# Transformer block: normalisation, masked attention, shared and routed top-2 experts

A Trainium2 kernel in raw Bass, and a series of changes to it. Each change is traced through the code, then its result is given.

The 2048 tokens pass in `NC` = 4 chunks of 512 through layer norm on VectorE, transposes and projections on TensorE into the PSUM tensor `ps`, and copies on ScalarE. The parts of q and k go to `q_scr` and `k_scr`, and SP loads them group by group into the two slots of `qst` and `kst`; a flag chooses between one softmax shift taken from a bound on the norms and a shift stored per row. For each of `NG` = 16 groups TensorE computes scores into three buffers of two PSUM banks, ScalarE takes exponentials, VectorE and GpSimd do the merging and masking, and the accumulators stand in banks 6 and 7. Output projection, shared experts and top-2 routed experts follow. Each engine runs its own program, and only semaphores order one engine against another.

## The inputs

The reference program's inputs, by name, type and shape:

~~~text
L0_attn_x: float32 [2, 1024, 256]
L0_attn_wq: float32 [256, 256]
L0_attn_wk: float32 [256, 64]
L0_attn_wv: float32 [256, 64]
L0_attn_wo: float32 [256, 256]
L0_ffn_w_router: float32 [8, 256]
L0_ffn_wg: float32 [8, 640, 256]
L0_ffn_wu: float32 [8, 640, 256]
L0_ffn_wd: float32 [8, 256, 640]
L0_ffn_sg: float32 [2, 640, 256]
L0_ffn_su: float32 [2, 640, 256]
L0_ffn_sd: float32 [2, 256, 640]
~~~

## The kernel

This version passes the check below. Parts that the changes do not touch are left out, as marked.

~~~python
from contextlib import ExitStack
import numpy as np
import concourse.bass as bass
from concourse import mybir
P = 128
B, L, D = 2, 1024, 256
T = B * L
NT = T // P
H, KV, HD = 32, 8, 8
REP = H // KV
BAND = 128
E, TOPK, I, NSH = 8, 2, 640, 2
KD = D // P
KI = I // P
NC = 4
CT = T // NC
TPC = CT // P
NG = B * KV
EPS = 1e-5
MASKED = -10000000000.0
LEAST = -88.7
SCALE = 1.0 / float(np.sqrt(np.float32(HD)))
BOUNDED = 40.0
ROUNDING = 1.02
PARTS = 3
ROWS = PARTS * PARTS * HD
SHIFT_ROWS = 2
PARTNERS = (3, 2, 2)
PAIR_ROWS = HD * sum(PARTNERS)
HALF = P // 2
assert PAIR_ROWS + SHIFT_ROWS <= HALF
NTILE = TOPK * T // P + E
NSLOT = NTILE * P
BLOCKS, BW = KD + 1, 2 * I
assert KI * D == BW
WSLOTS = 4
PRODUCTS = ((0, 0), (0, 1), (1, 0))
ALU = mybir.AluOpType
ACT = mybir.ActivationFunctionType
AX = mybir.AxisListType.X
# ... lines 41 to 46 left out
QC, KT = L // 512, L // P
FIRST = 1
QP, QW = L // (2 * P), 2 * P
RING = 12
BUFS = 3
LAG = 3
def slot_of(e):
    return (e + 2) % WSLOTS
def tiles_of(a):
    masked = [2 * a, 2 * a - 1 if a else 2, 2 * a + 1]
    return masked + [kt for kt in range(KT) if kt not in masked]
UNIT = [(a, kt) for a in range(QP) for kt in tiles_of(a)]
UNITS = len(UNIT)
def source_of(a):
    return a * KT
def below_of(a):
    return a * KT + 1
def own_of(a):
    return a * KT + 2
SOURCES = [source_of(a) for a in range(1, QP)]
EXP_NO = {k: i for i, k in enumerate(k for k in range(UNITS) if k not in SOURCES)}
NEXP = len(EXP_NO)
MERGE_NO = {own_of(0): 0}
for _a in range(1, QP):
    MERGE_NO[below_of(_a)], MERGE_NO[own_of(_a)] = 2 * _a - 1, 2 * _a
NMERGE = len(MERGE_NO)
# ... lines 73 to 80 left out
BUF = buffers()
SLOT = [k % RING for k in range(UNITS)]
# ... lines 83 to 104 left out
VALUE_NO, VALUES_AT = value_order()
MASK_OPS = 3 + 4 * (QP - 1)
def masks_before(k):
    a, kt = UNIT[k]
    m = 3 + 4 * (a - 1)
    if a == 0:
        return {0: 2, 1: 3}.get(kt)
    return {below_of(a): m + 2, source_of(a): m + 3, own_of(a): m + 4}.get(k)
def build(nc, x, wq, wk, wv, wo, wr, wexp, wsh, out):
    q_scr = nc.dram_tensor("q_scr", [PARTS, NG, HD, REP * L], BF16).ap()
    k_scr = nc.dram_tensor("k_scr", [PARTS, NG * HD, L], BF16).ap()
    shift_scr = nc.dram_tensor("shift_scr", [NG, SHIFT_ROWS, REP * KT, P], BF16).ap()
    w_scr = nc.dram_tensor("w_scr", [E * BLOCKS, P, 2, BW], F32).ap()
    o_scr = nc.dram_tensor("o_scr", [QC, NG, REP, 2 * HD, CT], F32).ap()
    xn_scr = nc.dram_tensor("xn_scr", [T + P, D], F32).ap()
    ctx = ExitStack()
    with ctx:
        def sb(name, shape, dt=F32):
            return ctx.enter_context(nc.sbuf_tensor(name, shape, dt))[tuple(slice(None) for _ in shape)]
        def sem(name):
            return ctx.enter_context(nc.semaphore(name))
# ... lines 126 to 162 left out
        WEXP = BLOCKS * BW
        WSLOT = 2 * WEXP
        ARENA = 29952
        fence = sb("fence", [P, 2 * WSLOT + ARENA])
        start = nc.sbuf_base - 4 * (2 * WSLOT + ARENA)
        def at(name, shape, dt, word):
            return nc.alloc_sbuf_tensor_at(name, shape, dt, offset=start + 4 * word)[tuple(slice(None) for _ in shape)]
# ... lines 170 to 172 left out
        HR = 3
# ... lines 174 to 178 left out
        def carve(n):
            a = arena[:, top[0]:top[0] + n]
            top[0] += n
            assert top[0] <= ARENA, top[0]
            return a
# ... lines 184 to 250 left out
        ps = ctx.enter_context(nc.psum_tensor("ps", [P, 8, 512], F32))[:, :, :]
# ... lines 252 to 270 left out
        c_xlo, s_hi, s_split, e_xlo, e_hThi, r_pos, r_pos_hot, r_place = (sem(n) for n in (
            "c_xlo", "s_hi", "s_split", "e_xlo", "e_hThi", "r_pos", "r_pos_hot", "r_place"))
        s_gu, s_act, s_hid, s_down, s_out = (sem(n) for n in ("s_gu", "s_act", "s_hid", "s_down", "s_out"))
        e_in = [sem("e_in0"), sem("e_in1")]
        e_tx, e_xT, e_gu, e_act, e_hid, e_th, e_hT, e_mm, e_y = (sem(n) for n in (
            "e_tx", "e_xT", "e_gu", "e_act", "e_hid", "e_th", "e_hT", "e_mm", "e_y"))
        row_out = [sem(f"row_out{c}") for c in range(NC)]
        e_added = [sem("e_added0"), sem("e_added1")]
        y_free, now_ix = sem("y_free"), sem("now_ix")
        shift_low, shift_high = sem("shift_low"), sem("shift_high")
        apart = sem("apart")
        ln_var, ln_sd = sem("ln_var"), sem("ln_sd")
        first_const, zero_ready, ident_ready = sem("first_const"), sem("zero_ready"), sem("ident_ready")
        x_in = [sem(f"x_in{c}") for c in range(NC)]
        a_sq, a_norm, u_norm, u_top, u_root, u_row, u_bias, u_flag = (sem(n) for n in (
            "a_sq", "a_norm", "u_norm", "u_top", "u_root", "u_row", "u_bias", "u_flag"))
        u_shift, u_step, a_normax = sem("u_shift"), sem("u_step"), sem("a_normax")
        band_ready = sem("band_ready")
        N_FIRST = 4
        N_CONST = 13
        A_LN = 2 * TPC + 1 + TPC - 1
        A_DVE = A_LN
        C_DVE = 4 + TPC + 2 * TPC + 1 + TPC - 1
        QK_STORE = 16 * 3
        STACK_IN = 16 * 2 * PARTS
        PAIR_IN = 2 * (STACK_IN + 16)
        block = ctx.enter_context(nc.Block())
        def wait_apart(eng, what, value):
            eng.wait_ge(what, value)
            eng.sem_inc(apart, 1)
        def layernorm(eng, src, dst, base, n0, xn_done, round_):
            n = n0
            for t in range(TPC):
                nc.vector.bn_stats(stats[:, t, :], src(t)).then_inc(dve_step, 1)
                n += 1
            for t in range(TPC):
                wait_apart(eng, dve_step, base + n0 + t + 1)
                nc.vector.bn_aggr(meanvar[:, t, :], stats[:, t, :]).then_inc(dve_step, 1)
                n += 1
# ... lines 310 to 323 left out
        LEAST_PAIRS = TOPK * T // P // 2
# ... lines 325 to 341 left out
        def _(sp):
            def load_rows(eng, t0, t1, c):
                eng.dma_start(xres[:, t0:t1, :], x[t0 * P:t1 * P, :].rearrange("(t p) d -> p t d", p=P)) \
                    .then_inc(x_in[c], 16)
            load_rows(sp, 0, TPC // 2, 0)
            for one in (*qk_stored, m_scores, shift_stored, *o_stored, c_proj, c_kept, m_shift, s_hid, s_out, e_xT,
# ... lines 348 to 364 left out
            def load_stack(n, s):
                for half in range(2):
                    x0, r0 = half * (REP // 2 * L), half * HALF + SHIFT_ROWS
                    for r, m in enumerate(PARTNERS):
                        sp.dma_start(qst[r0:r0 + m * HD, s, :, :],
                                     q_scr[0:m, ds(n, 1), :, x0:x0 + REP // 2 * L].rearrange("a o d x -> (o d) a x")) \
                            .then_inc(st_in[s], 16)
                        sp.dma_start(kst[r0:r0 + m * HD, s, :],
                                     k_scr[r, ds(n * HD, HD), :].unsqueeze(1).to_broadcast([HD, m, L])) \
                            .then_inc(st_in[s], 16)
                        r0 += m * HD
            for c in range(NC - 1):
                store_parts(sp, c)
                if c == QC - 1:
                    for n in range(QC):
                        sp.wait_ge(qk_stored[n], QK_STORE + FIRST)
                    sp.wait_ge(const, N_CONST)
                    for n in range(2):
                        load_stack(n, n)
            sp.wait_ge(shift_stored, 32 + FIRST)
            def load_shift(n, s):
                for half in range(2):
                    r0, n0 = half * HALF, half * (REP // 2 * KT)
                    sp.dma_start(qst[r0:r0 + SHIFT_ROWS, s, :, :],
                                 shift_scr[ds(n, 1), :, n0:n0 + REP // 2 * KT, :]
                                 .rearrange("o a (h t) q -> (o a) h (t q)", h=REP // 2)).then_inc(st_in[s], 16)
            sp.wait_ge(u_flag, 1)
            with sp.If(sp.value_load(flag[0:1, 0:1], min_val=0, max_val=1) > 0):
                for qc in range(QC):
                    sp.wait_ge(qk_stored[qc], B * QK_STORE + FIRST)
                with sp.Fori(0, NG) as n:
                    sp.wait_ge(m_scores, n * (REP * KT) + FIRST)
                    load_all_products(n)
                    sp.wait_ge(m_shift, n + 1 + FIRST)
                    sp.dma_start(shift_scr[ds(n, 1)].rearrange("o a r q -> r (o a) q"), shift[0:REP * KT, :, :]) \
                        .then_inc(shift_stored, 16)
                sp.wait_ge(shift_stored, 32 + 16 * NG + FIRST)
                sp.wait_ge(m_scores, NG * REP * KT + FIRST)
                sp.wait_ge(shift_low, 2)
                sp.wait_ge(shift_high, 2)
                load_shift(0, 0)
                load_shift(1, 1)
            with sp.Else():
                for s in range(2):
                    sp.wait_ge(shift_low, s + 1)
                    sp.wait_ge(shift_high, s + 1)
                    sp.sem_inc(st_in[s], 32)
                sp.wait_ge(u_bias, 1)
                sp.dma_start(shift_scr[:, 0].rearrange("n r q -> n (r q)").rearrange("n (y x) -> n y x", x=512),
                             shift_fill).then_inc(shift_stored, 16)
                sp.wait_ge(shift_stored, 48 + FIRST)
            def load_pair(n, s):
                load_stack(n, s)
                load_shift(n, s)
            def store_acc(n, qc):
                sp.wait_ge(acc_free, n * QC + (2 + qc + 1))
                for h in range(REP):
                    sp.dma_start(o_scr[qc, ds(n, 1), h, :, :].rearrange("o r t -> (o r) t"),
                                 osb[32 * h:32 * h + 2 * HD, qc, :]).then_inc(o_stored[qc], 16)
            def load_raw(n, blocks, first):
                for p in range(2):
                    sp.wait_ge(w_split, n * 2 + (p + 1))
                    sp.dma_start(raw[:, p, :], blocks[ds(n * 2 + (p - first), 1)].rearrange("o p n -> (o p) n")) \
                        .then_inc(w_raw[p], 16)
            def store_split(n):
                for p in range(2):
                    sp.wait_ge(w_split, n * 2 + (p + 3))
                    sp.dma_start(w_scr[ds(n * 2 + p, 1)].rearrange("o p w n -> (o p) (w n)"),
                                 w_staged[:, p].rearrange("p w n -> p (w n)").bitcast(F32)).then_inc(w_stored[p], 16)
            SPLIT_PAIRS = E * BLOCKS // 2
            def load_next(n):
                if isinstance(n, int) and n >= SPLIT_PAIRS:
                    load_raw(n, wsh, E * BLOCKS)
                else:
                    load_raw(n, wexp, 0)
# ... lines 440 to 453 left out
            LOOPED = SPLIT_PAIRS // 2 - 1
# ... lines 455 to 487 left out
            def store_rows(c):
                sp.wait_ge(s_out, c * TPC + TPC + FIRST)
                sp.dma_start(out[c * CT:(c + 1) * CT, :].rearrange("(t p) d -> p t d", p=P),
                             xres[:, c * TPC:(c + 1) * TPC, :]).then_inc(row_out[c], 16)
            for c in range(NC - 1):
                store_rows(c)
# ... lines 494 to 511 left out
        def _(pool):
            n = [0]
            def step(ins):
                n[0] += 1
                ins.then_inc(pool_step, 1)
                pool.wait_ge(pool_step, n[0])
            step(nc.gpsimd.memset(ident[:, :], 0.0))
            nc.gpsimd.affine_select(out=ident[:, :], in_=ident[:, :], compare_op=ALU.not_equal, fill=1.0, base=0,
                                    pattern=[[-1, P]], channel_multiplier=1).then_inc(ident_ready, 1)
            nc.gpsimd.memset(zero[:, :], 0.0).then_inc(zero_ready, 1)
            pool.wait_ge(zero_ready, 1)
            for p, rows in enumerate((xn_scr, out)):
                pool.dma_start(rows[T:T + P, :], zero).then_inc(e_added[p], 16)
            step(nc.gpsimd.memset(headsum[:, :, :], 1.0))
            for w, rows in enumerate((REP * HD, HD)):
                step(nc.gpsimd.affine_select(out=headsum[:, w, :], in_=headsum[:, w, :], compare_op=ALU.is_ge, fill=0.0,
                                             base=0, pattern=[[-rows, 32]], channel_multiplier=1))
                nc.gpsimd.affine_select(out=headsum[:, w, :], in_=headsum[:, w, :], compare_op=ALU.is_ge, fill=0.0,
                                        base=rows - 1, pattern=[[rows, 32]], channel_multiplier=-1) \
                    .then_inc(first_const, 1)
            nc.gpsimd.memset(ones_row[:, :], 1.0).then_inc(const, 1)
            step(nc.gpsimd.memset(before[:, :], 1.0))
            nc.gpsimd.affine_select(out=before[:, :], in_=before[:, :], compare_op=ALU.is_gt, fill=0.0, base=0,
                                    pattern=[[1, P]], channel_multiplier=-1).then_inc(const, 1)
            nc.gpsimd.memset(onesb[:, :], 1.0).then_inc(const, 1)
            nc.gpsimd.iota(steps[:, :], [[1, NTILE]], base=0, channel_multiplier=0,
                           allow_small_or_imprecise_dtypes=True).then_inc(const, 1)
            nc.gpsimd.memset(tile_first[:, :], 1.0).then_inc(const, 1)
            nc.gpsimd.iota(adds_before[:, :].rearrange("p (i a) -> p i a", a=2), [[16, NTILE // 2], [16, 2]], base=0,
                           channel_multiplier=0, allow_small_or_imprecise_dtypes=True).then_inc(const, 1)
            nc.gpsimd.iota(row_no[:, :], [[0, NTILE]], base=0, channel_multiplier=1,
                           allow_small_or_imprecise_dtypes=True).then_inc(const, 1)
            nc.gpsimd.iota(column[:, :], [[1, P]], base=0, channel_multiplier=0,
                           allow_small_or_imprecise_dtypes=True).then_inc(const, 1)
            nc.gpsimd.iota(token_less_T[:, :], [[P, NT]], base=-T, channel_multiplier=1,
                           allow_small_or_imprecise_dtypes=True).then_inc(const, 1)
            nc.gpsimd.iota(tile_starts[:, :], [[P, NTILE + 1]], base=0, channel_multiplier=0,
                           allow_small_or_imprecise_dtypes=True).then_inc(const, 1)
            for p in range(2):
                pool.wait_ge(e_added[p], 16)
            nc.gpsimd.iota(prio[:, :, :], [[0, NT], [-1, E]], base=E, channel_multiplier=0,
                           allow_small_or_imprecise_dtypes=True).then_inc(const, 1)
            pool.wait_ge(a_xn, 2)
            step(nc.gpsimd.memset(vaug[:, :, :, :], 0.0))
            nc.gpsimd.memset(vaug[:, :, :, HD:2 * HD], 1.0).then_inc(first_const, 1)
            wide = (2 * KT - 1) * P
            step(nc.gpsimd.memset(bandmask[:, :], MASKED))
            step(nc.gpsimd.affine_select(out=bandmask[:, :], in_=bandmask[:, :], compare_op=ALU.is_gt, fill=0.0,
                                         base=(KT - 1) * P, pattern=[[-1, wide]], channel_multiplier=1))
            nc.gpsimd.affine_select(out=bandmask[:, :], in_=bandmask[:, :], compare_op=ALU.is_ge, fill=0.0,
                                    base=BAND - (KT - 1) * P, pattern=[[1, wide]], channel_multiplier=-1) \
                .then_inc(band_ready, 1)
            for keep, own in ((keep_own, True), (keep_below, False)):
                step(nc.gpsimd.memset(keep[:, :], 1.0))
                nc.gpsimd.affine_select(out=keep[:, :], in_=keep[:, :], compare_op=ALU.is_ge if own else ALU.is_gt, fill=0.0,
                                        base=0, pattern=[[-1 if own else 1, P]], channel_multiplier=1 if own else -1) \
                    .then_inc(keep_ready, 1)
            def keep_part(dst, src, own):
                nc.gpsimd.affine_select(
                    out=dst, in_=src, compare_op=ALU.is_ge if own else ALU.is_gt, fill=0.0, base=0,
                    pattern=[[0, REP], [-1 if own else 1, P]], channel_multiplier=1 if own else -1).then_inc(masked, 1)
            def exp_done(n, k):
                wait_apart(pool, s_free, n * NEXP + (BUFS + EXP_NO[k] + 1))
            def mask_pair(n, a):
                left, right = slice(0, P), slice(P, QW)
# ... lines 577 to 580 left out
                else:
                    below = prob[:, SLOT[below_of(a)]]
                    back, v = tenant_before(source_of(a), SLOT)
                    pool.wait_ge(p_free, n * UNITS + (UNITS * (1 - back) + VALUE_NO[v] + 1))
                    exp_done(n, below_of(a))
                    keep_part(both[:, :, left], below[:, :, left], True)
                    wait_apart(pool, masked, n * MASK_OPS + (3 + 4 * (a - 1) + 1))
                    keep_part(below[:, :, left], below[:, :, left], False)
                exp_done(n, own_of(a))
                keep_part(both[:, :, right], own[:, :, right], False)
                wait_apart(pool, masked, n * MASK_OPS + (3 + 4 * (a - 1) + 3 if a else 2))
                keep_part(own[:, :, right], own[:, :, right], True)
            with pool.Fori(0, NG) as n_:
                for a in range(QP):
                    mask_pair(n_, a)
            def stage(dst, src, n):
                nc.gpsimd.tensor_copy(dst, src).then_inc(now_ix, 1)
                wait_apart(pool, now_ix, n)
            def gather(j, p, n):
                need = pool.value_load(tile_need[0:1, ds(j, 1)], min_val=1, max_val=E)
                wait_apart(pool, w_ready, need)
                stage(now_from[:, p:p + 1], slot_from[:, ds(j, 1)], n)
                nc.gpsimd.indirect_dma_start(
                    out=xsb[:, p, :], out_offset=None, in_=xn_scr,
                    in_offset=bass.IndirectOffsetOnAxis(ap=now_from[:, p:p + 1].bitcast(U32), axis=0)).then_inc(e_in[p], 16)
            def add(j, i, p, n):
                pool.wait_ge(e_y, j + 1 + FIRST)
                stage(now_to[:, p:p + 1], slot_to[:, ds(j, 1)], n)
                after = pool.value_load(tile_after[0:1, ds(j, 1)], min_val=16, max_val=16 * (NTILE // 2 + 1))
                wait_apart(pool, e_added[1 - p], after)
                nc.gpsimd.indirect_dma_start(
                    out=out, in_=ysb[:, p, :], in_offset=None, compute_op=ALU.add,
                    out_offset=bass.IndirectOffsetOnAxis(ap=now_to[:, p:p + 1].bitcast(U32), axis=0)) \
                    .then_inc(e_added[p], 16)
                pool.wait_ge(e_added[1 - p], i * 16 + (16 * p + 16))
                pool.sem_inc(y_free, 1)
            pool.wait_ge(c_kept, 16 * NC + FIRST)
            pool.wait_ge(r_index, 2)
            pool.wait_ge(r_tiles, 5)
            pool.wait_ge(row_out[0], 16)
            gather(0, 0, 1)
            gather(1, 1, 2)
            for p in range(2):
                pool.wait_ge(e_tx, p + 1)
                gather(p + 2, p, p + 3)
            for c in range(NC):
                pool.wait_ge(row_out[c], 16)
            def pair_rows(i):
                for p in range(2):
                    j = i * 2 + p
                    pool.wait_ge(e_tx, j + 3)
                    gather(j + 4, p, i * 4 + (p * 2 + 5))
                    add(j, i, p, i * 4 + (p * 2 + 6))
# ... lines 634 to 637 left out
        def _(act):
            act.sem_inc(s_free, BUFS)
            def root(n):
                act.wait_ge(ln_var, n)
                nc.scalar.activation(rstd[:, :], rstd[:, :], ACT.Sqrt).then_inc(ln_sd, 1)
            def xT1_out(c):
                act.wait_ge(a_tp, c + 1)
                for k in range(KD):
                    nc.scalar.copy(x1T[:, c % 2, k, :], ps[:, k, :]).then_inc(a_xT, 1)
            def first_parts(c):
                qc = c % QC
                act.wait_ge(qk_stored[qc], c // QC * QK_STORE + FIRST)
                for m in range(3):
                    r = P if m < 2 else KV * HD
                    act.wait_ge(a_proj, c * 3 + m + 1)
                    nc.scalar.copy(parts[0:r, qc, m, 0, :], ps[0:r, 2 + m, :]).then_inc(a_p0, 1)
                    act.wait_ge(a_p0, c * 3 + m + 1)
                    nc.scalar.activation(squares[0:r, qc, m, :], parts[0:r, qc, m, 0, :], ACT.Square).then_inc(a_sq, 1)
                    act.wait_ge(a_rem, c * 3 + m + 1)
                    nc.scalar.copy(parts[0:r, qc, m, 1, :], rem[0:r, qc, m, :]).then_inc(a_p1, 1)
            act.dma_start(xres[:, TPC // 2:TPC, :], x[TPC // 2 * P:TPC * P, :].rearrange("(t p) d -> p t d", p=P)) \
                .then_inc(x_in[0], 16)
            for dst, w in ((wq_sb, wq), (wk_sb, wk), (wv_sb, wv), (wo_sb, wo), (wr_sb, wr)):
                act.dma_start(dst, w.rearrange("(k p) n -> p k n", p=P)).then_inc(w_in, 16)
            root(1)
            xT1_out(0)
            root(2)
            for c in range(NC):
                first_parts(c)
                if c + 1 < NC:
                    xT1_out(c + 1)
                if c + 2 < NC:
                    root(c + 3)
            store_parts(act, NC - 1)
            act.wait_ge(u_top, 1)
            nc.scalar.activation(norm_row[0:1, 3:4], norm_row[0:1, 2:3], ACT.Sqrt).then_inc(u_root, 1)
            act.wait_ge(const, N_CONST)
            nc.scalar.activation(exp_of_one[0:1, :], ones_row[0:1, 0:1], ACT.Exp)
            act.wait_ge(u_shift, 1)
            for s in range(2):
                nc.scalar.copy(qst[HALF:HALF + 1, s, :, :].rearrange("p h q -> p (h q)"),
                               ps[HALF:HALF + 1, 7, 128:129].to_broadcast([1, REP // 2 * L])).then_inc(shift_high, 1)
            act.sem_inc(p_free, UNITS)
            for n in range(NG):
                for k in EXP_NO:
                    back, v = tenant_before(k, SLOT)
                    act.wait_ge(p_free, n * UNITS + (UNITS * (1 - back) + VALUE_NO[v] + 1))
                    act.wait_ge(s_ready, n * UNITS + (k + 1))
                    if k in MERGE_NO:
                        act.wait_ge(merged, n * NMERGE + (MERGE_NO[k] + 1))
                    score = ps[:, 2 * BUF[k]:2 * BUF[k] + 2, :]
                    if k == source_of(0):
# ... lines 690 to 695 left out
            def x2_out(c):
                act.wait_ge(c_tp, c + 1)
                for k in range(KD):
                    nc.scalar.copy(x2T[:, 0, k, ds(c * CT, CT)], ps[:, 6 + k, :]).then_inc(c_xT, 1)
                act.dma_start(xn_scr[ds(c * CT, CT), :].rearrange("(t p) d -> p t d", p=P), xnc).then_inc(c_kept, 16)
            STEPS = NSH * KI
            def shared(c, more):
                for q in range(STEPS):
                    act.wait_ge(s_gu, c * STEPS + (q + 1))
                    act.wait_ge(s_hid, c * STEPS + max(q - 1, 0) + FIRST)
                    nc.scalar.activation(gsh[:, q % 2, :], ps[:, 2 * (q % 2), :], ACT.Silu).then_inc(s_act, 1)
                    act.wait_ge(s_hid, c * STEPS + (q + 1 + FIRST))
                    nc.scalar.copy(hsh[:, q % HR, 0, :], hsf[:, q % 2, :]).then_inc(s_hi, 1)
                    if more and q == 4:
# ... lines 710 to 714 left out
            with act.Fori(0, NC - 1) as c:
                shared(c, True)
            act.wait_ge(c_lsb, NC + FIRST)
            nc.scalar.activation(rt[:, 0, :, :], logits[:, :, :], ACT.Exp, scale=-1.0).then_inc(r_exp, 1)
            shared(NC - 1, False)
            def xT_out(j, p):
                act.wait_ge(e_tx, j + 1)
                nc.scalar.copy(xsT[:, p, 0], ps[:, 7, 0:D].rearrange("p (k t) -> p k t", k=KD)).then_inc(e_xT, 1)
            def hT_out(j, p):
                act.wait_ge(e_th, j + 1)
                nc.scalar.copy(hidT[:, p, 0].rearrange("p k t -> p (k t)"),
                               ps[:, 4:6, :].rearrange("p b n -> p (b n)")[:, 0:I]).then_inc(e_hThi, 1)
            def gate(j, p):
                act.wait_ge(e_gu, j + 1)
                nc.scalar.activation(gact[:, p, :], ps[:, 0:3, :].rearrange("p b n -> p (b n)")[:, 0:I], ACT.Silu) \
                    .then_inc(e_act, 1)
# ... lines 731 to 733 left out
            def pair(i):
                for p in range(2):
                    j = i * 2 + p
                    hT_out(j, p)
                    gate(j + 1, 1 - p)
                    xT_out(j + 2, p)
            act.wait_ge(r_tiles, 5)
            j = for_pairs(act, 1, pair) * 2 + 2
            hT_out(j, 0)
# ... lines 743 to 745 left out
        def _(dve):
# ... lines 747 to 749 left out
            dve.sem_inc(y_free, 1)
            nc.vector.memset(squares[KV * HD:P, :, 2, :], 0.0).then_inc(first_const, 1)
            nc.vector.memset(qst[:, :, :, :].bitcast(F32), 0.0).then_inc(const, 1)
            nc.vector.memset(kst[:, :, :], 1.0).then_inc(const, 1)
            def norm1(c):
                dve.wait_ge(x_in[c], 16 if c else 32)
                layernorm(dve, lambda t: xres[:, c * TPC + t, :], lambda t: xn1[:, c % 2, t, :], c * A_LN, 0, a_xn, c + 1)
            def last_parts(c):
# ... lines 758 to 773 left out
            norm1(1)
            dve.wait_ge(first_const, N_FIRST)
            for c in range(NC):
                last_parts(c)
# ... lines 778 to 780 left out
            dve.wait_ge(a_normax, NC + FIRST)
            dve.wait_ge(const, N_CONST)
            nc.vector.reduce_max(norm[0:96, :], norms[0:96, :], AX).then_inc(u_norm, 1)
            dve.wait_ge(u_row, 1)
# ... lines 785 to 792 left out
            dve.wait_ge(u_root, 1)
            nc.vector.tensor_scalar(norm_row[0:1, 4:5], norm_row[0:1, 3:4], BOUNDED, None, ALU.is_le).then_inc(u_step, 1)
            dve.wait_ge(u_step, 3)
            nc.vector.tensor_scalar(flag[0:1, :], norm_row[0:1, 4:5], -1.0, 1.0, ALU.mult, ALU.add).then_inc(u_flag, 1)
            nc.vector.scalar_tensor_tensor(out=norm_row[0:1, 5:6], in0=norm_row[0:1, 3:4], scalar=-1.0 / SCALE,
                                           in1=norm_row[0:1, 4:5], op0=ALU.mult, op1=ALU.mult).then_inc(u_flag, 1)
            dve.wait_ge(u_shift, 1)
            for s in range(2):
                nc.vector.tensor_copy(qst[0:1, s, :, :].rearrange("p h q -> p (h q)"),
                                      ps[0:1, 7, 128:129].to_broadcast([1, REP // 2 * L])).then_inc(shift_low, 1)
            dve.wait_ge(shift_high, 2)
            nc.vector.tensor_copy(shift_fill, ps[:, 7, 128:129].to_broadcast([P, 512])).then_inc(u_bias, 1)
            base = NC * A_DVE
            dve.wait_ge(u_flag, 2)
            with dve.If(dve.value_load(flag[0:1, 0:1], min_val=0, max_val=1) > 0):
                dve.wait_ge(band_ready, 1)
                with dve.Fori(0, NG) as g:
                    for q in range(REP * KT):
                        wait_apart(dve, m_scores, g * (REP * KT) + (q + 1) + FIRST)
                        w0 = (KT - 1 - q % KT) * P
# ... lines 813 to 824 left out
            def stage_values(g, s):
                nc.vector.tensor_copy(vst[:, s, :, :], vaug[:, ds(g, 1), :, :].rearrange("p o t c -> p (o t) c")) \
                    .then_inc(v_staged, 1)
            def acc_out(g, qc):
                dve.wait_ge(p_free, g * UNITS + (UNITS + (qc + 1) * (UNITS // QC)))
                dve.wait_ge(o_stored[qc], g * (16 * REP) + FIRST)
                nc.vector.tensor_copy(osb[:, qc, :], ps[:, 6 + qc, :]).then_inc(acc_free, 1)
            def half_of(k, right):
                part = slice(P, QW) if right else slice(0, P)
                return ps[:, 2 * BUF[k]:2 * BUF[k] + 2, :].rearrange("p b (h q) -> p (b h) q", q=QW)[:, :, part]
            def merge_left(g, a):
                wait_apart(dve, s_ready, g * UNITS + (below_of(a) + 1))
                nc.vector.copy_predicated(half_of(below_of(a), False),
                                          keep_own[:, :].bitcast(I32).unsqueeze(1).to_broadcast([P, REP, P]),
                                          half_of(source_of(a), False)).then_inc(merged, 1)
# ... lines 840 to 846 left out
            def merge_pair(g, a):
                merge_left(g, a)
                merge_right(g, a)
# ... lines 850 to 856 left out
            SPLIT_PAIRS = E * BLOCKS // 2
            def shared_place(n, p):
                j, block = divmod(n * 2 + p - E * BLOCKS, BLOCKS)
                return wr_all[:, j, block, 0, :], wr_all[:, j, block, 1, :]
            def group(g, s, into, stored, more):
                split(g, 0, into, stored)
                merge_pair(g, 1)
                split(g, 1, into, stored)
                merge_pair(g, 2)
                acc_out(g, 0)
                merge_pair(g, 3)
                merge_right(g + 1, 0)
                acc_out(g, 1)
                if more:
                    stage_values(g + 2, s)
# ... lines 872 to 880 left out
            def x_rows(c, t):
                return xres[:, ds(c * TPC + t, 1), :].rearrange("p o d -> p (o d)")
            first_base = base
            INVERT = 4
            def invert(c, i):
                if i == 0:
                    dve.wait_ge(c_in, c * 64 + 64)
                n = CT // INVERT
                nc.vector.reciprocal(denom[:, :, i * n:(i + 1) * n], denom[:, :, i * n:(i + 1) * n]).then_inc(dve_step, 1)
            def normalize(c):
                dve.wait_ge(dve_step, c * C_DVE + (first_base + INVERT))
                nc.vector.tensor_tensor(numer, numer, denom, ALU.mult).then_inc(c_oT, 1)
# ... lines 893 to 911 left out
            def logits_out(c):
                dve.wait_ge(c_lg, c + 1)
                nc.vector.tensor_scalar(logits[:, ds(c * TPC, TPC), :],
                                        ps[:, 6, 0:TPC * E].rearrange("p (t e) -> p t e", t=TPC), LEAST, None,
                                        ALU.max).then_inc(c_lsb, 1)
            STEPS = NSH * KI
# ... lines 918 to 960 left out
            def link(ins):
                count[0] += 1
                ins.then_inc(dve_step, 1)
                dve.wait_ge(dve_step, count[0])
# ... lines 965 to 974 left out
            def select_first():
                dve.wait_ge(r_exp, 1)
                link(nc.vector.tensor_scalar(score, rt[:, 0], 1.0, None, ALU.add))
                link(nc.vector.reciprocal(score, score))
                best(score, m1, first)
            def select_second():
                link(nc.vector.scalar_tensor_tensor(out=s2, in0=first, scalar=-4.0, in1=score, op0=ALU.mult, op1=ALU.add))
                best(s2, m2, second)
                link(nc.vector.tensor_tensor(sel, first, second, ALU.add))
                nc.vector.tensor_copy(selb[:, :, :], sel).then_inc(r_sel, 1)
            def weigh():
                link(nc.vector.tensor_tensor(wsum, m1, m2, ALU.add))
                link(nc.vector.reciprocal(wsum, wsum))
                link(nc.vector.tensor_tensor(w1, m1, wsum, ALU.mult))
                link(nc.vector.tensor_tensor(w2, m2, wsum, ALU.mult))
# ... lines 990 to 1027 left out
            def count_tiles_and_place():
                count_tiles()
                place()
# ... lines 1031 to 1079 left out
            def tiles_and_table():
                tiles()
                slot_table()
# ... lines 1083 to 1086 left out
            def up(j, p):
                dve.wait_ge(e_act, j + 1)
                nc.vector.tensor_tensor(hid[:, p, :], gact[:, p, :],
                                        ps[:, 0:3, :].rearrange("p b n -> p (b n)")[:, I:2 * I], ALU.mult) \
                    .then_inc(e_hid, 1)
            def xT_low(j, p):
                dve.wait_ge(e_xT, j + 1 + FIRST)
                nc.vector.tensor_tensor(xsT[:, p, 1], ps[:, 7, 0:D].rearrange("p (k t) -> p k t", k=KD),
                                        xsT[:, p, 0].bitcast(F32), ALU.subtract).then_inc(e_xlo, 1)
# ... lines 1096 to 1101 left out
            def y_out(j, p):
                dve.wait_ge(e_mm, j + 1 + FIRST)
                wait_apart(dve, y_free, j + 1)
                nc.vector.tensor_scalar(ysb[:, p, :], ps[:, 6, 0:D], slot_w[:, ds(j, 1)], None, ALU.mult).then_inc(e_y, 1)
# ... lines 1106 to 1122 left out
        def _(pe):
            def transpose_x(c):
                pe.wait_ge(a_xn, c + 1)
                for k in range(KD):
                    for t in range(TPC):
                        last = nc.tensor.transpose(ps[:, k, t * P:(t + 1) * P], xn1[:, c % 2, t, k * P:(k + 1) * P],
                                                   ident[:, :])
                last.then_inc(a_tp, 1)
            def idle_turns(bank, n):
                for _ in range(n):
                    nc.tensor.transpose(ps[:, bank, 0:P], ident[:, :], ident[:, :])
            pe.wait_ge(ident_ready, 1)
            idle_turns(7, 24)
            transpose_x(0)
            pe.wait_ge(first_const, N_FIRST)
            pe.wait_ge(w_in, 16 * 5)
            for c in range(NC):
                pe.wait_ge(a_xT, c * KD + KD)
                for m in range(3):
                    w = wq_sb[:, :, m * P:(m + 1) * P] if m < 2 else wk_sb
                    r = P if m < 2 else KV * HD
                    pe.wait_ge(a_p1, c * 3 + (m + 1))
                    for k in range(KD):
                        last = nc.tensor.matmul(ps[0:r, 2 + m, :], w[:, k, :], x1T[:, c % 2, k, :],
                                                start=(k == 0), stop=(k == KD - 1))
                    last.then_inc(a_proj, 1)
                if c + 1 < NC:
                    transpose_x(c + 1)
                pe.wait_ge(a_vsb, c + FIRST)
                for t in range(TPC):
                    for k in range(KD):
                        last = nc.tensor.matmul(ps[:, 5, t * 64:(t + 1) * 64], x1T[:, c % 2, k, t * P:(t + 1) * P],
                                                wv_sb[:, k, :], start=(k == 0), stop=(k == KD - 1))
                last.then_inc(a_v, 1)
                pe.wait_ge(a_normax, c + FIRST)
                pe.wait_ge(a_sq, c * 3 + 3)
                for m in range(3):
                    last = nc.tensor.matmul(ps[32 * m:32 * m + 32, 6, :], headsum[:, m // 2, :],
                                            squares[:, c % QC, m, :], start=True, stop=True)
                last.then_inc(a_norm, 1)
            pe.wait_ge(u_norm, 1)
            nc.tensor.transpose(ps[0:1, 7, 0:96], norm[0:96, :], ident[0:96, 0:96]).then_inc(u_row, 1)
            pe.wait_ge(u_flag, 2)
            pe.wait_ge(const, N_CONST)
            nc.tensor.matmul(ps[:, 7, 128:129], ones_row[0:1, :], norm_row[0:1, 5:6], start=True, stop=True) \
                .then_inc(u_shift, 1)
            pe.wait_ge(a_p2, NC * 3)
            with pe.If(pe.value_load(flag[0:1, 0:1], min_val=0, max_val=1) > 0):
                pe.wait_ge(u_bias, 1)
                with pe.Fori(0, NG) as n:
                    pe.wait_ge(m_in, n * STACK_IN + STACK_IN)
                    for h in range(REP):
                        for qt in range(KT):
                            q = h * KT + qt
                            pe.wait_ge(m_free, n * (REP * KT) + (q + 1))
                            for half in range(2):
                                last = nc.tensor.matmul(ps[:, 2 * (q % 2) + half, :], gqst[0:ROWS, h, qt * P:(qt + 1) * P],
                                                        gkst[0:ROWS, half * 512:(half + 1) * 512], start=True, stop=True)
                            last.then_inc(m_scores, 1)
                    pe.wait_ge(m_free, n * (REP * KT) + (REP * KT + 2))
# ... lines 1183 to 1185 left out
            def scores(n, s, turn, k):
                if k == 0:
                    pe.wait_ge(st_in[s], turn * PAIR_IN + PAIR_IN)
                back, v = tenant_before(k, BUF)
                if v in EXP_NO:
                    pe.wait_ge(s_free, n * NEXP + (BUFS - back * NEXP + EXP_NO[v] + 1))
                if v in (source_of(a) for a in range(QP)):
                    a = UNIT[v][0]
                    pe.wait_ge(merged, n * NMERGE + (MERGE_NO[own_of(a)] + 1))
                a, kt = UNIT[k]
                for half in range(2):
                    r0 = half * HALF
                    last = nc.tensor.matmul(ps[:, 2 * BUF[k] + half, :], kst[r0:r0 + HALF, s, kt * P:(kt + 1) * P],
                                            qst[r0:r0 + HALF, s, :, a * QW:(a + 1) * QW], start=True, stop=True)
                last.then_inc(s_ready, 1)
# ... lines 1201 to 1215 left out
            def turn_of(n, s, turn, j, before, after):
                ahead = j + LAG
                if ahead < UNITS:
                    scores(n, s, turn, ahead)
                elif after:
                    scores(n + 1, 1 - s, turn + s, ahead - UNITS)
                for back, k in VALUES_AT[j]:
                    if not back:
                        values(n, s, k)
                    elif before:
                        values(n - 1, 1 - s, k)
            SPILL = 1 + max(j for j in range(UNITS) if any(back for back, _ in VALUES_AT[j]))
            def group(n, s, turn):
                for j in range(SPILL, UNITS):
                    turn_of(n, s, turn, j, True, True)
                for j in range(SPILL):
                    turn_of(n + 1, 1 - s, turn + s, j, True, True)
            for k in range(LAG):
                scores(0, 0, 0, k)
            for j in range(SPILL):
                turn_of(0, 0, 0, j, False, True)
            pe.wait_ge(u_bias, 1)
            with pe.Fori(0, NG // 2 - 1) as it:
                group(it * 2, 0, it)
                group(it * 2 + 1, 1, it)
            group(NG - 2, 0, NG // 2 - 1)
            for j in range(SPILL, UNITS):
                turn_of(NG - 1, 1, NG // 2 - 1, j, True, False)
            for j in range(SPILL):
                for back, k in VALUES_AT[j]:
                    if back:
# ... lines 1247 to 1272 left out
            def ranks():
                pe.wait_ge(r_sel, 1)
                sel = selb[:, :, :].rearrange("p t e -> p (t e)")
                nc.tensor.matmul(ps[:, 6, 0:NT * E], before[:, :], sel, start=True, stop=True)
                nc.tensor.matmul(ps[:, 7, 0:NT * E], onesb[:, :], sel, start=True, stop=True).then_inc(r_rank, 1)
# ... lines 1278 to 1287 left out
            STEPS = NSH * KI
# ... lines 1289 to 1336 left out
            pe.wait_ge(r_tiles, 5)
            def routed_xT(j, p, half):
                pe.wait_ge(e_in[p], half * 16 + 16)
                pe.wait_ge(e_xlo, j + FIRST)
                for k in range(KD):
                    last = nc.tensor.transpose(ps[:, 7, k * P:(k + 1) * P], xsb[:, p, k * P:(k + 1) * P], ident[:, :])
                last.then_inc(e_tx, 1)
            PIECES = [(n0, min(512, 2 * I - n0)) for n0 in range(0, 2 * I, 512)]
            def slot_tile(j):
                return pe.value_load(tile_slot[0:1, ds(j, 1)], min_val=0, max_val=WSLOTS - 1)
            def routed_up_first(j, p, slot, later=True):
                pe.wait_ge(e_xlo, j + 1 + FIRST)
                if later:
                    pe.wait_ge(e_act, j)
                routed_up(p, slot, PIECES[0:1])
# ... lines 1352 to 1407 left out
_OUT = ((B, L, D), "float32")
def kernel(**inputs):
# ... lines 1410 to 1429 left out
    args = [nc.dram_tensor(k, v.shape, mybir.dt.from_np(v.dtype), kind="ExternalInput").ap() for k, v in arrays.items()]
    args.append(nc.dram_tensor("out", (T + P, D), F32, kind="ExternalOutput").ap())
# ... lines 1432 to 1435 left out
~~~

## The check

Each version is built for the chip and then run in the instruction-level simulator with its race detector on. The run must end, and the outputs must be finite and agree with the reference within bounds. A version can fail by a data race (a PSUM bank conflict among them), a semaphore race, a deadlock, NaN or inf, wrong values, a read of memory that it has not written, or a refusal by the build. The simulator fills memory that was never written with NaN and refuses most reads of bytes that still belong to an earlier tile.

## Change 1, to the kernel above

~~~diff
--- before.py
+++ after.py
@@ -1166,9 +1166,9 @@
             pe.wait_ge(const, N_CONST)
             nc.tensor.matmul(ps[:, 7, 128:129], ones_row[0:1, :], norm_row[0:1, 5:6], start=True, stop=True) \
                 .then_inc(u_shift, 1)
+            pe.wait_ge(u_bias, 1)
             pe.wait_ge(a_p2, NC * 3)
             with pe.If(pe.value_load(flag[0:1, 0:1], min_val=0, max_val=1) > 0):
-                pe.wait_ge(u_bias, 1)
                 with pe.Fori(0, NG) as n:
                     pe.wait_ge(m_in, n * STACK_IN + STACK_IN)
                     for h in range(REP):
@@ -1234,7 +1234,6 @@
                 scores(0, 0, 0, k)
             for j in range(SPILL):
                 turn_of(0, 0, 0, j, False, True)
-            pe.wait_ge(u_bias, 1)
             with pe.Fori(0, NG // 2 - 1) as it:
                 group(it * 2, 0, it)
                 group(it * 2 + 1, 1, it)
~~~

The change replaces the tensor engine's two waits on `u_bias`, one inside the `If` and one before the main `Fori`, by a single wait after the `u_shift` matmul. Two things are to be checked: whether `u_bias` reaches 1 without any instruction the tensor engine issues after that wait, and whether every read of `ps[:, 7, 128:129]` ends before a later matmul writes that bank.

`u_bias` is raised by VectorE's copy into `shift_fill`, in front of which VectorE waits for `u_shift` at 1 and `shift_high` at 2. ScalarE raises `shift_high` with its two copies into `qst[HALF:HALF + 1, s, :, :]`, both behind `act.wait_ge(u_shift, 1)`. `u_shift` comes from the matmul directly in front of the new wait. The `const` count of 13 that ScalarE also awaits comes from eleven GpSimd fills and two VectorE fills. The chain ends in work TensorE has already issued, so the wait is met.

Five instructions read `ps[:, 7, 128:129]`: two ScalarE copies, two VectorE copies into row 0 of `qst`, and the copy into `shift_fill`. An increment attached to an engine instruction fires at its completion. VectorE's queue is strict FIFO, so its two row copies precede the fill, and `dve.wait_ge(shift_high, 2)` puts ScalarE's two before it. `u_bias` at 1 thus marks all five reads as ended.

The `If`, the first `scores` and the main `Fori` all follow the new wait in TensorE's program. The deleted waits asked for the same 1 later on.

Verdict: it passes the check.

Result: the version passed the check.

## Change 2, to the kernel above

~~~diff
--- before.py
+++ after.py
@@ -529,6 +529,10 @@
                 nc.gpsimd.affine_select(out=headsum[:, w, :], in_=headsum[:, w, :], compare_op=ALU.is_ge, fill=0.0,
                                         base=rows - 1, pattern=[[rows, 32]], channel_multiplier=-1) \
                     .then_inc(first_const, 1)
+            step(nc.gpsimd.memset(vaug[:, :, :, :], 0.0))
+            nc.gpsimd.memset(vaug[:, :, :, HD:2 * HD], 1.0).then_inc(first_const, 1)
+            nc.gpsimd.memset(qst[:, :, :, :].bitcast(F32), 0.0).then_inc(const, 1)
+            nc.gpsimd.memset(kst[:, :, :], 1.0).then_inc(const, 1)
             nc.gpsimd.memset(ones_row[:, :], 1.0).then_inc(const, 1)
             step(nc.gpsimd.memset(before[:, :], 1.0))
             nc.gpsimd.affine_select(out=before[:, :], in_=before[:, :], compare_op=ALU.is_gt, fill=0.0, base=0,
@@ -551,9 +555,6 @@
                 pool.wait_ge(e_added[p], 16)
             nc.gpsimd.iota(prio[:, :, :], [[0, NT], [-1, E]], base=E, channel_multiplier=0,
                            allow_small_or_imprecise_dtypes=True).then_inc(const, 1)
-            pool.wait_ge(a_xn, 2)
-            step(nc.gpsimd.memset(vaug[:, :, :, :], 0.0))
-            nc.gpsimd.memset(vaug[:, :, :, HD:2 * HD], 1.0).then_inc(first_const, 1)
             wide = (2 * KT - 1) * P
             step(nc.gpsimd.memset(bandmask[:, :], MASKED))
             step(nc.gpsimd.affine_select(out=bandmask[:, :], in_=bandmask[:, :], compare_op=ALU.is_gt, fill=0.0,
@@ -655,8 +656,6 @@
                     nc.scalar.activation(squares[0:r, qc, m, :], parts[0:r, qc, m, 0, :], ACT.Square).then_inc(a_sq, 1)
                     act.wait_ge(a_rem, c * 3 + m + 1)
                     nc.scalar.copy(parts[0:r, qc, m, 1, :], rem[0:r, qc, m, :]).then_inc(a_p1, 1)
-            act.dma_start(xres[:, TPC // 2:TPC, :], x[TPC // 2 * P:TPC * P, :].rearrange("(t p) d -> p t d", p=P)) \
-                .then_inc(x_in[0], 16)
             for dst, w in ((wq_sb, wq), (wk_sb, wk), (wv_sb, wv), (wo_sb, wo), (wr_sb, wr)):
                 act.dma_start(dst, w.rearrange("(k p) n -> p k n", p=P)).then_inc(w_in, 16)
             root(1)
~~~

The change moves the `vaug` memsets earlier without their `a_xn` wait, adds GpSimd memsets of `qst` and `kst` that increment `const`, and removes ScalarE's load into `xres`. Two things are to be checked: whether `const` at `N_CONST` means that every fill of `qst`, `kst` and the constants has finished, and whether `x_in[0]` reaches 32 with all rows `norm1(0)` reads loaded.

`const` had 13 increments, eleven from GpSimd and two from VectorE's memsets of `qst` and `kst`, which is `N_CONST`. VectorE keeps both memsets and GpSimd gains two, so there are now 15. Thirteen is met with two fills outstanding: GpSimd's own thirteen suffice without VectorE's, and VectorE's two with GpSimd's first eleven suffice without `tile_starts` and `prio`.

The fills themselves also collide. GpSimd's `nc.gpsimd.memset(qst[:, :, :, :].bitcast(F32), 0.0)` covers the bytes of `nc.vector.memset(qst[:, :, :, :].bitcast(F32), 0.0)`. Up to that line GpSimd waits only on `pool_step` and `zero_ready`, both its own. The two writes of `qst` are unordered, a data race. Both store zeros, so the overlap alone would not damage `qst` on a chip.

`load_rows(sp, 0, TPC // 2, 0)` gives `x_in[0]` 16 and loads tiles 0 and 1. The deleted ScalarE load gave the other 16 with tiles 2 and 3. `norm1(0)` awaits 32, so VectorE would stall there. That further fault lies behind VectorE's opening memsets, so the race is met first.

Verdict: it fails with a data race.

Result: the version failed with a data race.

~~~text
RaceCondition: Single-core race (core 0)
WRITE(arena_50) without proper synchronization with prior op WRITE(arena_50) which is DVE instruction #2, but this WRITE is only synchronized with DVE instructions through #0.
Prior Instruction I-3330 : DVE Memset out=[dt.float32@arena_50_set+21632:[[29952, 128], [1, 2048]]] mode=Const constant=0  update:S[const]++1
Current Instruction I-816 :  PL Memset out=[dt.float32@arena_50_set+21632:[[29952, 128], [1, 2048]]] mode=Const constant=0  update:S[const]++1
~~~

## Change 3, to the kernel above

~~~diff
--- before.py
+++ after.py
@@ -384,7 +384,7 @@
             sp.wait_ge(shift_stored, 32 + FIRST)
             def load_shift(n, s):
                 for half in range(2):
-                    r0, n0 = half * HALF, half * (REP // 2 * KT)
+                    r0, n0 = half * HALF + PAIR_ROWS, half * (REP // 2 * KT)
                     sp.dma_start(qst[r0:r0 + SHIFT_ROWS, s, :, :],
                                  shift_scr[ds(n, 1), :, n0:n0 + REP // 2 * KT, :]
                                  .rearrange("o a (h t) q -> (o a) h (t q)", h=REP // 2)).then_inc(st_in[s], 16)
@@ -400,8 +400,6 @@
                         .then_inc(shift_stored, 16)
                 sp.wait_ge(shift_stored, 32 + 16 * NG + FIRST)
                 sp.wait_ge(m_scores, NG * REP * KT + FIRST)
-                sp.wait_ge(shift_low, 2)
-                sp.wait_ge(shift_high, 2)
                 load_shift(0, 0)
                 load_shift(1, 1)
             with sp.Else():
~~~

The change makes `load_shift` write its rows of `qst` starting at `half * HALF + PAIR_ROWS`, and drops the `shift_low` and `shift_high` waits before its first calls. Two things are to be checked: whether the rows `load_shift` writes are disjoint from those `load_stack` fills, and whether the engines' copies into `qst` rows 0 and `HALF` are ordered before the first `scores` reads them.

`load_stack` starts at row `half * HALF + SHIFT_ROWS` and advances by `m * HD` over `PARTNERS` 3, 2, 2. In half 0 it fills rows 2–25, 26–41 and 42–57; in half 1 it fills 66–89, 90–105 and 106–121. `PAIR_ROWS` is 8 × 7 = 56, so `load_shift` now writes rows 56–57 and 120–121, the last two rows of the third partner in each half. `load_pair` issues `load_stack(n, s)` and then `load_shift(n, s)` into one slot with no wait between. The Trainium skill's page "DMA: Bandwidth & Descriptors" says that sharing a queue does not order two DMAs; only a wait on the first one's completion does. Both DMAs write rows 56–57 of `qst` unordered, a data race, and either the query part or the shift is lost.

In the `If` branch TensorE waits for `u_bias`, which follows both engines' copies, before the matmuls that raise `m_scores`, and SP awaits their count. The `Else` branch keeps its `shift_low` and `shift_high` waits. The copies into rows 0 and `HALF` stay ordered before the first `scores`.

Verdict: it fails with a data race.

Result: the version failed with a data race.

~~~text
RaceCondition: Single-core race (core 0)
WRITE(arena_50) without proper synchronization with prior op WRITE(arena_50) that updates st_in0 to 304, but this WRITE only waited on st_in0 >= 224. Both are SDMA packets (numbered per (queue, engine) ring, over the whole run, in the order their producers registered them): prior is packets on HWDGE queue of SP (qSPDynamicHW) engines 0,1,2,3,4,5,6,7 (#54 on engine 0); current is packets on HWDGE queue of SP (qSPDynamicHW) engines 0,1 (#62 on engine 0): the two DMAs spray these bytes over their engines differently (or the simulator does not know which engine moves which byte of one of them, as  [cut]
[cut]
~~~

## Change 4, on top of change 1

~~~diff
--- before.py
+++ after.py
@@ -277,7 +277,7 @@
         row_out = [sem(f"row_out{c}") for c in range(NC)]
         e_added = [sem("e_added0"), sem("e_added1")]
         y_free, now_ix = sem("y_free"), sem("now_ix")
-        shift_low, shift_high = sem("shift_low"), sem("shift_high")
+        shift_rows = sem("shift_rows")
         apart = sem("apart")
         ln_var, ln_sd = sem("ln_var"), sem("ln_sd")
         first_const, zero_ready, ident_ready = sem("first_const"), sem("zero_ready"), sem("ident_ready")
@@ -400,14 +400,12 @@
                         .then_inc(shift_stored, 16)
                 sp.wait_ge(shift_stored, 32 + 16 * NG + FIRST)
                 sp.wait_ge(m_scores, NG * REP * KT + FIRST)
-                sp.wait_ge(shift_low, 2)
-                sp.wait_ge(shift_high, 2)
+                sp.wait_ge(shift_rows, 4)
                 load_shift(0, 0)
                 load_shift(1, 1)
             with sp.Else():
                 for s in range(2):
-                    sp.wait_ge(shift_low, s + 1)
-                    sp.wait_ge(shift_high, s + 1)
+                    sp.wait_ge(shift_rows, 2 * s + 2)
                     sp.sem_inc(st_in[s], 32)
                 sp.wait_ge(u_bias, 1)
                 sp.dma_start(shift_scr[:, 0].rearrange("n r q -> n (r q)").rearrange("n (y x) -> n y x", x=512),
@@ -676,7 +674,7 @@
             act.wait_ge(u_shift, 1)
             for s in range(2):
                 nc.scalar.copy(qst[HALF:HALF + 1, s, :, :].rearrange("p h q -> p (h q)"),
-                               ps[HALF:HALF + 1, 7, 128:129].to_broadcast([1, REP // 2 * L])).then_inc(shift_high, 1)
+                               ps[HALF:HALF + 1, 7, 128:129].to_broadcast([1, REP // 2 * L])).then_inc(shift_rows, 1)
             act.sem_inc(p_free, UNITS)
             for n in range(NG):
                 for k in EXP_NO:
@@ -799,8 +797,7 @@
             dve.wait_ge(u_shift, 1)
             for s in range(2):
                 nc.vector.tensor_copy(qst[0:1, s, :, :].rearrange("p h q -> p (h q)"),
-                                      ps[0:1, 7, 128:129].to_broadcast([1, REP // 2 * L])).then_inc(shift_low, 1)
-            dve.wait_ge(shift_high, 2)
+                                      ps[0:1, 7, 128:129].to_broadcast([1, REP // 2 * L])).then_inc(shift_rows, 1)
             nc.vector.tensor_copy(shift_fill, ps[:, 7, 128:129].to_broadcast([P, 512])).then_inc(u_bias, 1)
             base = NC * A_DVE
             dve.wait_ge(u_flag, 2)
~~~

The change merges `shift_low` and `shift_high` into one semaphore, `shift_rows`, and removes VectorE's wait before the copy into `shift_fill`. Two things are to be checked: whether `shift_rows` at `2 * s + 2` means that both copies into slot `s` of `qst` have landed, and whether ScalarE's reads of `ps` bank 7 are ordered against the `shift_fill` copy and later matmuls into that bank.

`shift_rows` takes four increments: VectorE raises it for `s` = 0 and 1, and ScalarE raises it for `s` = 0 and 1. Both engines start from `u_shift`, and neither waits for the other. For `s` = 0 SP asks for 2, which VectorE's pair alone can supply while row `HALF` of slot 0 is unwritten. The count of 2 does not name slot 0's two copies.

ScalarE's copies read `ps[HALF:HALF + 1, 7, 128:129]`, partition 64 of bank 7. VectorE's row copies read partition 0, another quadrant. The `shift_fill` copy reads `ps[:, 7, 128:129]`, all 128 partitions, so it enters the quadrant 64–95 too. In the version it starts from, `dve.wait_ge(shift_high, 2)` held that copy until ScalarE had finished; now both sides follow `u_shift` and no wait orders one against the other. The Trainium skill's page "PSUM — Partial Sum Buffer" counts two reads by different engines in one bank and quadrant as a collision. `u_bias`, which TensorE awaits, no longer covers ScalarE's reads either.

A ScalarE copy reads the bank before it raises `shift_rows`, so the bank conflict is met before the ambiguous count.

Verdict: it fails with a data race.

Result: the version failed with a data race.

~~~text
PsumBankConflict: PSUM bank conflict (core 0): Activation READ(ps) and the earlier DVE READ(ps) both use PSUM bank 7, partitions 64-95, and nothing orders them: the earlier instruction is DVE instruction #102 and engine Activation is only synchronized with DVE instructions through #99. Two engines may not access one 2048-byte PSUM bank within the same 32-partition quadrant at the same time, reads included and whether or not their bytes overlap (here partitions 0-127 on DVE and 64-64 on Activation): the bank is one single-ported RAM per partition and the hardware does not arbitrate. On trn2 the NEFF runs to completion and NRT reports TRAINIUM_NC_ERROR_TYPE_PSUM_COLLISION (NRT_EXEC_COMPLETED_WITH_ERR, code 1004), a colliding read can return corrupted data and a colliding Activation or DVE write is mostly dropped; measured for every pairing of a PE write, an Activation read or write and a DVE read or write in one block, clean across quadrants and across banks. Order the two with a semaphore wait, or put them on different banks. (neuron-cc's scheduler fences such pairs, in a pass concourse does not run; Tile serializes the accesses to each PSUM bank.)
[cut]
~~~

## Change 5, to the kernel above

~~~diff
--- before.py
+++ after.py
@@ -277,7 +277,7 @@
         row_out = [sem(f"row_out{c}") for c in range(NC)]
         e_added = [sem("e_added0"), sem("e_added1")]
         y_free, now_ix = sem("y_free"), sem("now_ix")
-        shift_low, shift_high = sem("shift_low"), sem("shift_high")
+        shift_rows = sem("shift_rows")
         apart = sem("apart")
         ln_var, ln_sd = sem("ln_var"), sem("ln_sd")
         first_const, zero_ready, ident_ready = sem("first_const"), sem("zero_ready"), sem("ident_ready")
@@ -400,14 +400,12 @@
                         .then_inc(shift_stored, 16)
                 sp.wait_ge(shift_stored, 32 + 16 * NG + FIRST)
                 sp.wait_ge(m_scores, NG * REP * KT + FIRST)
-                sp.wait_ge(shift_low, 2)
-                sp.wait_ge(shift_high, 2)
+                sp.wait_ge(shift_rows, 4)
                 load_shift(0, 0)
                 load_shift(1, 1)
             with sp.Else():
                 for s in range(2):
-                    sp.wait_ge(shift_low, s + 1)
-                    sp.wait_ge(shift_high, s + 1)
+                    sp.wait_ge(shift_rows, 2 * s + 2)
                     sp.sem_inc(st_in[s], 32)
                 sp.wait_ge(u_bias, 1)
                 sp.dma_start(shift_scr[:, 0].rearrange("n r q -> n (r q)").rearrange("n (y x) -> n y x", x=512),
@@ -676,7 +674,7 @@
             act.wait_ge(u_shift, 1)
             for s in range(2):
                 nc.scalar.copy(qst[HALF:HALF + 1, s, :, :].rearrange("p h q -> p (h q)"),
-                               ps[HALF:HALF + 1, 7, 128:129].to_broadcast([1, REP // 2 * L])).then_inc(shift_high, 1)
+                               ps[HALF:HALF + 1, 7, 128:129].to_broadcast([1, REP // 2 * L])).then_inc(shift_rows, 1)
             act.sem_inc(p_free, UNITS)
             for n in range(NG):
                 for k in EXP_NO:
@@ -799,8 +797,8 @@
             dve.wait_ge(u_shift, 1)
             for s in range(2):
                 nc.vector.tensor_copy(qst[0:1, s, :, :].rearrange("p h q -> p (h q)"),
-                                      ps[0:1, 7, 128:129].to_broadcast([1, REP // 2 * L])).then_inc(shift_low, 1)
-            dve.wait_ge(shift_high, 2)
+                                      ps[0:1, 7, 128:129].to_broadcast([1, REP // 2 * L])).then_inc(shift_rows, 1)
+            dve.wait_ge(shift_rows, 4)
             nc.vector.tensor_copy(shift_fill, ps[:, 7, 128:129].to_broadcast([P, 512])).then_inc(u_bias, 1)
             base = NC * A_DVE
             dve.wait_ge(u_flag, 2)
~~~

The change merges `shift_low` and `shift_high` into one semaphore, `shift_rows`, with waits at 4 and, in the `Else` branch, at `2 * s + 2`. Two things are to be checked: whether `shift_rows` at 4 means that ScalarE's copies have ended before VectorE fills `shift_fill`, and whether `2 * s + 2` means that both copies into slot `s` of `qst` have landed before `st_in[s]` rises.

Four instructions raise `shift_rows`: VectorE's copies into row 0 of slots 0 and 1, and ScalarE's copies into row `HALF` of slots 0 and 1. VectorE waits for 4 before it copies `ps[:, 7, 128:129]` into `shift_fill`. Four of four increments leave none outstanding, so both of ScalarE's reads of bank 7 have ended there. That place holds.

In the `Else` branch SP waits for `2 * s + 2`, which is 2 for `s` = 0. VectorE issues its two copies with no wait between them, and ScalarE does the same. Both engines start from `u_shift`, and neither waits for the other before its copies. The value 2 can therefore come from VectorE's pair, from ScalarE's pair, or from one of each, and only the last can mean slot 0. This is a semaphore race on `shift_rows`.

Suppose VectorE's pair comes first. SP passes and adds 32 to `st_in[0]`; with the 192 from `load_stack` that makes `PAIR_IN` = 224. TensorE runs `scores(0, 0, 0, k)` before its `u_bias` wait, so it can read row 64 of `qst` slot 0 while ScalarE's copy is still outstanding.

Verdict: it fails with a semaphore race.

Result: the version failed with a semaphore race.

~~~text
SemaphoreRace: SP (I-201) waits for semaphore $195 shift_rows >= 2, which can be met by DVE (I-3515) (incremented it to 1), DVE (I-3516) (incremented it to 2) and also by Activation (I-1554) (incremented it to 3), Activation (I-1555) (incremented it to 4): on hardware the wait may pass after either.
~~~

## Change 6, to the kernel above

~~~diff
--- before.py
+++ after.py
@@ -277,7 +277,7 @@
         row_out = [sem(f"row_out{c}") for c in range(NC)]
         e_added = [sem("e_added0"), sem("e_added1")]
         y_free, now_ix = sem("y_free"), sem("now_ix")
-        shift_low, shift_high = sem("shift_low"), sem("shift_high")
+        shift_rows = sem("shift_rows")
         apart = sem("apart")
         ln_var, ln_sd = sem("ln_var"), sem("ln_sd")
         first_const, zero_ready, ident_ready = sem("first_const"), sem("zero_ready"), sem("ident_ready")
@@ -400,19 +400,16 @@
                         .then_inc(shift_stored, 16)
                 sp.wait_ge(shift_stored, 32 + 16 * NG + FIRST)
                 sp.wait_ge(m_scores, NG * REP * KT + FIRST)
-                sp.wait_ge(shift_low, 2)
-                sp.wait_ge(shift_high, 2)
+                sp.wait_ge(shift_rows, 4)
                 load_shift(0, 0)
                 load_shift(1, 1)
             with sp.Else():
-                for s in range(2):
-                    sp.wait_ge(shift_low, s + 1)
-                    sp.wait_ge(shift_high, s + 1)
-                    sp.sem_inc(st_in[s], 32)
                 sp.wait_ge(u_bias, 1)
                 sp.dma_start(shift_scr[:, 0].rearrange("n r q -> n (r q)").rearrange("n (y x) -> n y x", x=512),
                              shift_fill).then_inc(shift_stored, 16)
                 sp.wait_ge(shift_stored, 48 + FIRST)
+                load_shift(0, 0)
+                load_shift(1, 1)
             def load_pair(n, s):
                 load_stack(n, s)
                 load_shift(n, s)
@@ -529,6 +526,10 @@
                 nc.gpsimd.affine_select(out=headsum[:, w, :], in_=headsum[:, w, :], compare_op=ALU.is_ge, fill=0.0,
                                         base=rows - 1, pattern=[[rows, 32]], channel_multiplier=-1) \
                     .then_inc(first_const, 1)
+            step(nc.gpsimd.memset(vaug[:, :, :, :], 0.0))
+            nc.gpsimd.memset(vaug[:, :, :, HD:2 * HD], 1.0).then_inc(first_const, 1)
+            nc.gpsimd.memset(qst[:, :, :, :].bitcast(F32), 0.0).then_inc(const, 1)
+            nc.gpsimd.memset(kst[:, :, :], 1.0).then_inc(const, 1)
             nc.gpsimd.memset(ones_row[:, :], 1.0).then_inc(const, 1)
             step(nc.gpsimd.memset(before[:, :], 1.0))
             nc.gpsimd.affine_select(out=before[:, :], in_=before[:, :], compare_op=ALU.is_gt, fill=0.0, base=0,
@@ -551,9 +552,6 @@
                 pool.wait_ge(e_added[p], 16)
             nc.gpsimd.iota(prio[:, :, :], [[0, NT], [-1, E]], base=E, channel_multiplier=0,
                            allow_small_or_imprecise_dtypes=True).then_inc(const, 1)
-            pool.wait_ge(a_xn, 2)
-            step(nc.gpsimd.memset(vaug[:, :, :, :], 0.0))
-            nc.gpsimd.memset(vaug[:, :, :, HD:2 * HD], 1.0).then_inc(first_const, 1)
             wide = (2 * KT - 1) * P
             step(nc.gpsimd.memset(bandmask[:, :], MASKED))
             step(nc.gpsimd.affine_select(out=bandmask[:, :], in_=bandmask[:, :], compare_op=ALU.is_gt, fill=0.0,
@@ -655,8 +653,6 @@
                     nc.scalar.activation(squares[0:r, qc, m, :], parts[0:r, qc, m, 0, :], ACT.Square).then_inc(a_sq, 1)
                     act.wait_ge(a_rem, c * 3 + m + 1)
                     nc.scalar.copy(parts[0:r, qc, m, 1, :], rem[0:r, qc, m, :]).then_inc(a_p1, 1)
-            act.dma_start(xres[:, TPC // 2:TPC, :], x[TPC // 2 * P:TPC * P, :].rearrange("(t p) d -> p t d", p=P)) \
-                .then_inc(x_in[0], 16)
             for dst, w in ((wq_sb, wq), (wk_sb, wk), (wv_sb, wv), (wo_sb, wo), (wr_sb, wr)):
                 act.dma_start(dst, w.rearrange("(k p) n -> p k n", p=P)).then_inc(w_in, 16)
             root(1)
@@ -676,7 +672,7 @@
             act.wait_ge(u_shift, 1)
             for s in range(2):
                 nc.scalar.copy(qst[HALF:HALF + 1, s, :, :].rearrange("p h q -> p (h q)"),
-                               ps[HALF:HALF + 1, 7, 128:129].to_broadcast([1, REP // 2 * L])).then_inc(shift_high, 1)
+                               ps[HALF:HALF + 1, 7, 128:129].to_broadcast([1, REP // 2 * L])).then_inc(shift_rows, 1)
             act.sem_inc(p_free, UNITS)
             for n in range(NG):
                 for k in EXP_NO:
@@ -799,8 +795,8 @@
             dve.wait_ge(u_shift, 1)
             for s in range(2):
                 nc.vector.tensor_copy(qst[0:1, s, :, :].rearrange("p h q -> p (h q)"),
-                                      ps[0:1, 7, 128:129].to_broadcast([1, REP // 2 * L])).then_inc(shift_low, 1)
-            dve.wait_ge(shift_high, 2)
+                                      ps[0:1, 7, 128:129].to_broadcast([1, REP // 2 * L])).then_inc(shift_rows, 1)
+            dve.wait_ge(shift_rows, 4)
             nc.vector.tensor_copy(shift_fill, ps[:, 7, 128:129].to_broadcast([P, 512])).then_inc(u_bias, 1)
             base = NC * A_DVE
             dve.wait_ge(u_flag, 2)
~~~

The change merges the shift semaphores into `shift_rows`, calls `load_shift` in the `Else` branch, moves the `vaug` memsets earlier, adds GpSimd memsets of `qst` and `kst`, and removes ScalarE's load into `xres`. Two things are to be checked: whether `x_in[0]` reaches the 32 that `norm1(0)` awaits, and whether `const` at `N_CONST` means that every fill of `qst` and `kst` has finished.

`load_rows(sp, 0, TPC // 2, 0)` raises `x_in[0]` by 16 and loads tiles 0 and 1 of `xres`. The deleted ScalarE DMA raised it by the other 16 and loaded tiles 2 and 3. `norm1(0)` waits for 32 and reads tiles 0 to 3, so 16 leaves VectorE stalled. This is one fault, but it lies behind VectorE's first memsets.

Those memsets meet a fault earlier. `const` counted eleven GpSimd fills and VectorE's fills of `qst` and `kst`, 13 in all. GpSimd now fills `qst` and `kst` as well, so 15 increments stand against `N_CONST` = 13, and 13 leaves two fills uncovered. VectorE's `nc.vector.memset(qst[:, :, :, :].bitcast(F32), 0.0)` remains, so two engines write every byte of `qst`. In front of its own fill GpSimd waits only on `pool_step` and `zero_ready`, which GpSimd itself raises.

Nothing orders the two writes of `qst`, so the start of the kernel holds a data race. Both write zeros, so the overlap alone would leave a chip's `qst` intact; the missing 16 of `x_in[0]` would still stall it.

Verdict: it fails with a data race.

Result: the version failed with a data race.

~~~text
RaceCondition: Single-core race (core 0)
WRITE(arena_50) without proper synchronization with prior op WRITE(arena_50) which is DVE instruction #2, but this WRITE is only synchronized with DVE instructions through #0.
Prior Instruction I-3327 : DVE Memset out=[dt.float32@arena_50_set+21632:[[29952, 128], [1, 2048]]] mode=Const constant=0  update:S[const]++1
Current Instruction I-813 :  PL Memset out=[dt.float32@arena_50_set+21632:[[29952, 128], [1, 2048]]] mode=Const constant=0  update:S[const]++1
~~~
